# A change to a kernel

A Trainium2 kernel in Tile for eight cores. Each change is traced through the code before it is run; then its result is given, and at the end why.

## The inputs

From the reference program:

~~~python
kernel_name = 'mk_sandwich_d1_jaxref_r8_70da3d'
~~~

The reference program's inputs, by name, type and shape, before any split over the cores:

~~~text
L0_attn_x: bfloat16 [4, 512, 256]
L0_attn_Wqkv: bfloat16 [256, 768]
L0_attn_Wlr: bfloat16 [256, 12]
L0_attn_Wm: bfloat16 [256, 4]
L0_attn_bm: bfloat16 [4]
L0_attn_Ws: bfloat16 [256, 4]
L0_attn_bs: bfloat16 [4]
L0_attn_Wo: bfloat16 [256, 256]
L0_attn_w0: bfloat16 [4, 64, 64]
L0_attn_w1: bfloat16 [4, 64, 64]
L0_attn_w2: bfloat16 [4, 64, 64]
L0_attn_o_norm_g: bfloat16 [64]
L0_attn_qk_scale: bfloat16 [256, 2]
L0_attn_qk_offset: bfloat16 [256, 2]
L0_ffn_proj1: bfloat16 [1024, 256]
L0_ffn_proj1_bias: bfloat16 [1024]
L0_ffn_proj2: bfloat16 [256, 1024]
L0_ffn_proj2_bias: bfloat16 [256]
L0_ffn_gate_w: bfloat16 [256, 8]
~~~

## The kernel

This version passes the check below. Parts that the changes do not touch are left out, as marked.

~~~python
import math
import ml_dtypes
import numpy as np
import concourse.bass as bass
from concourse import mybir
F32, F16, BF16 = mybir.dt.float32, mybir.dt.float16, mybir.dt.bfloat16
ALU = mybir.AluOpType
ACT = mybir.ActivationFunctionType
AX = mybir.AxisListType
ET = mybir.EngineType
NS = [
    (4.0848, -6.8946, 2.927),
    (3.9505, -6.3029, 2.6377),
    (3.7418, -5.5913, 2.3037),
    (2.8769, -3.1427, 1.2046),
    (2.8366, -3.0525, 1.2012),
]
LR_INV = float(0.01 + np.log(-np.expm1(-0.01)))
GROUPS = [list(range(8))]
ORDER = (1, 2, 0)
SLOT = {1: 0, 2: 1, 0: 2}
US = (slice(0, 64), slice(64, 128))
def input_shard_spec():
    h = "hbm"
    return {
        "L0_attn_x": (("core_a", "core_b"), None, None),
        "L0_attn_Wlr": (None, h),
# ... lines 28 to 37 left out
class Filler:
    def __init__(self, active=30):
        self.now = 0.0
        self.queue = []
        self.active = active
        self.room = dict(a=0.0, d=0.0, p=0.0, g=0.0, c=0.0)
    def add(self, *gens):
        for g in gens:
            self.queue.append([g, self.now, None])
            self._peek(self.queue[-1])
    def push(self, g):
        self.add(g)
        return len(self.queue) - 1
    def _peek(self, e):
        e[2] = next(e[0], None)
        if e[2] is None:
            self.queue.remove(e)
            return False
        return True
    def _step(self, e):
        eng, cost = e[2][:2]
        extra = e[2][2] if len(e[2]) > 2 else 0
        e[1] = max(self.now, e[1]) + (cost + extra) / 1000 + (0.5 if eng == "p" else 0.4)
        self._peek(e)
    def slot(self, dt, a=0.45, d=0.42, p=0.4, g=0.9, c=1.0):
        for k, r in dict(a=a, d=d, p=p, g=g, c=c).items():
            self.room[k] = min(self.room[k] + r * dt * 1000, 300.0) if r else min(self.room[k], 0.0)
        for e in list(self.queue[: self.active]):
            while e in self.queue:
                if e[2][0] == "wait":
                    if not e[2][1]() or not self._peek(e):
                        break
                    continue
                eng, cost = e[2][:2]
                if e[1] > self.now or self.room[eng] <= 0:
                    break
                self.room[eng] -= cost
                self._step(e)
        self.now += dt
    def _try(self, e):
        while e in self.queue:
            if e[2][0] != "wait":
                self._step(e)
                return True
            if not e[2][1]():
                return False
            if not self._peek(e):
                return True
        return False
    def finish(self, *gens):
        idle = 0
        want = [e for g in gens for e in self.queue if e[0] is g]
        while any(e in self.queue for e in want):
            moved = False
            for e in want:
                if e in self.queue:
                    moved |= self._try(e)
            if not moved and not any([self._try(e) for e in list(self.queue)]):
                idle += 1
                assert idle < 20, "background work is stuck"
            else:
                idle = 0
            self.now += 0.2
def kernel(tc, ins, outs):
    nc = tc.nc
    pe, dve, act, pool, sp = nc.tensor, nc.vector, nc.scalar, nc.gpsimd, nc.sync
    I = {k[3:]: v[tuple(slice(None) for _ in v.shape)] for k, v in ins.items()}
# ... lines 105 to 112 left out
        for i in range(16):
            sel[b_ * 32 + i, b_ * 16 + i] = 1
    e0_np = np.zeros((128, 128))
    e0_np[0] = 1
    cen = np.full((128, 2), -1.0 / 256)
    cb_np = np.concatenate([eye, e0_np, am, sel, cen], 1).astype(ml_dtypes.bfloat16)
    ch_np = np.concatenate([eye, est] + [(b / c) * est for a, b, c in NS[1:]], 1).astype(np.float16)
    cf_np = np.concatenate([a * est for a, b, c in NS] + [np.ones((128, 64))], 1).astype(np.float32)
    cb_d = nc.inline_tensor(cb_np, name="const_b")
    ch_d = nc.inline_tensor(ch_np, name="const_h")
    cf_d = nc.inline_tensor(cf_np, name="const_f")
    def mm(o, l, r, start=True, stop=True):
        return pe.matmul(o, l, r, start=start, stop=stop)
    def mm2(o, l, r, start=True, stop=True):
        for s in US:
            mm(o[s, :], l[s, :], r[s, :], start=start, stop=stop)
    with (
        tc.sbuf_pool(name="pers", bufs=1) as P1,
        tc.sbuf_pool(name="work", bufs=3) as WK,
        tc.psum_pool(name="ps", bufs=2) as PS,
        tc.manual_schedule(engines={ET.PE, ET.DVE, ET.Activation, ET.Pool, ET.SP}),
    ):
        F = Filler()
        slot = F.slot
        xb = P1.tile([128, 4, 256], BF16, name="xb")
        wq = P1.tile([128, 2, 394], BF16, name="wq")
        ch = P1.tile([128, 448], F16, name="ch")
        cb = P1.tile([128, 578], BF16, name="cb")
        cf = P1.tile([128, 384], F32, name="cf")
        wst = P1.tile([128, 3, 64], BF16, name="wst")
        wo = P1.tile([128, 2, 256], BF16, name="wo")
        qks = P1.tile([128, 4], BF16, name="qks")
        gbc = P1.tile([128, 64], BF16, name="gbc")
        bms = P1.tile([128, 4], BF16, name="bms")
        p1T = P1.tile([128, 2, 1024], BF16, name="p1T")
        p2r = P1.tile([128, 8, 256], BF16, name="p2r")
        p2n = P1.tile([128, 2, 1024], BF16, name="p2n")
        bias = P1.tile([128, 1280], BF16, name="bias")
        halfs = P1.tile([128, 8], F32, name="halfs")
        onesc = P1.tile([128, 1], F16, name="onesc")
        bias10 = P1.tile([128, 10], F32, name="bias10")
# ... lines 154 to 171 left out
        sp.dma_start(out=xb[:, 2:4, :], in_=xsrc[:, 2:4, :])
        sp.dma_start(out=cb[:], in_=cb_d[:])
        sp.dma_start(out=qks[:, 0:2], in_=I["attn_qk_scale"])
        sp.dma_start(out=qks[:, 2:4], in_=I["attn_qk_offset"])
# ... lines 176 to 178 left out
        bI = lambda i: ch[:, 192 + (i - 1) * 64 : 192 + i * 64]
        ident_b, e0 = cb[:, 0:128], cb[:, 128:256]
        amask = cb[:, 256:512]
        selb = cb[:, 512:576]
        negc = cb[:, 576:577]
        aI = lambda i: cf[:, i * 64 : (i + 1) * 64]
        ones_f = cf[:, 320:384]
        b1r, b2r = bias[:, 0:1024], bias[:, 1024:1280]
        WTs, W1bs = [], []
        for v in range(4):
            t0 = P1.tile([128, 128], BF16, name=f"wT0_{v}")
            t2 = P1.tile([128, 128], BF16, name=f"wT2_{v}")
            t1 = P1.tile([128, 128], BF16, name=f"w1b_{v}")
            for t in (t0, t2, t1):
                (dve if v < 2 else pool).memset(t[:], 0.0)
            WTs.append({0: t0, 2: t2})
            W1bs.append(t1)
        pool.memset(halfs[:, 0:4], 0.5)
        pool.memset(halfs[:, 4:8], -0.5)
        dve.memset(bias10[:, 0:6], LR_INV)
        dve.memset(bias10[:, 6:10], 0.0)
        dve.memset(onesc[:], 1.0 / 128)
        dve.memset(bias[:], 0.0)
        sp.dma_start(out=b1r[0:1, :], in_=I["ffn_proj1_bias"].unsqueeze(0))
        sp.dma_start(out=b2r[0:1, :], in_=I["ffn_proj2_bias"].unsqueeze(0))
        sp.dma_start(out=p2n[:], in_=I["ffn_proj2"].rearrange("(b p) e -> p b e", p=128))
        for k in range(2):
            sp.dma_start_transpose(out=p1T[:, k, :], in_=I["ffn_proj1"][:, k * 128 : (k + 1) * 128])
        for b in range(8):
            sp.dma_start_transpose(out=p2r[:, b, :], in_=I["ffn_proj2"][:, b * 128 : (b + 1) * 128])
        cbank = [[PS.tile([128, 512], F32, name=f"cb{j}{i}", tag=f"c{j}{i}", bufs=1) for i in "ab"] for j in range(3)]
        banks = [0.0, 0.0]
        def chain_ps(j, i):
            return cbank[j][i][:, 0:64]
        def bank(shape, dt, name):
            return PS.tile(shape, dt, name=name, tag="m")
        def free():
            banks.append(F.now + 0.6)
        def reserve(force=False):
            if banks and (force or banks[0] <= F.now):
                banks.pop(0)
                return True
            return False
        bank_free = ("wait", reserve)
        def W(shape, dt, name):
            return WK.tile(shape, dt, name=name)
        def bc2(ap):
            return ap.rearrange("p (u d) -> p u d", u=2)
        def small_pow(dst, src, e, n, p=128):
            o = 0 if e > 0 else 4
            pool.tensor_tensor(dst, src, halfs[0:p, o : o + n], ALU.pow)
        xnT = P1.tile([128, 2, 512], F16, name="xnT")
        vraw = P1.tile([128, 4, 128], F16, name="vraw")
        smt = P1.tile([128, 4, 10], F32, name="smt")
        zkv = [P1.tile([128, 256], F16, name=f"zkv{c}") for c in range(4)]
        zT = [P1.tile([128, 2, 128], F16, name=f"zT{c}") for c in range(3)]
        qT = [P1.tile([128, 128], F16, name=f"qT{c}") for c in range(4)]
        hfk = [P1.tile([128, 2], F32, name=f"hfk{c}") for c in range(3)]
        psi = [P1.tile([128, 2], F32, name=f"psi{c}") for c in range(3)]
        lr = P1.tile([128, 4, 6], F32, name="lr")
        mmb = P1.tile([128, 4], F32, name="mmb")
        scl = P1.tile([128, 4, 2], F32, name="scl")
        kls = [[P1.tile([128, 128], F16, name=f"kl{c}_{j}") for j in range(3)] for c in range(3)]
        done = set()
        wait = lambda key: ("wait", lambda: key in done)
        mv0 = P1.tile([128, 2], F32, name="mv0")
        hr0 = P1.tile([128, 1], F32, name="hr0")
        r0 = P1.tile([128, 1], F32, name="r0")
        def project(c):
# ... lines 248 to 267 left out
            yield "a", 264
            act.activation(xnT[:, :, c * 128 : (c + 1) * 128], tp[:], ACT.Copy)
            free()
            yield bank_free
# ... lines 272 to 279 left out
            if c == 3:
                yield "a", 158
                act.activation(vraw[:, c, :], pq[:, 128:256], ACT.Copy)
                free()
                done.add(("xnT", c))
                return
            yield "a", 264
            th = W([128, 256], F16, "p_th")
            act.activation(th[:], pq[:, 0:256], ACT.Tanh, scale=0.5)
            yield "a", 158
            act.activation(vraw[:, c, :], pq[:, 128:256], ACT.Copy)
            yield "d", 335
            z = zkv[c]
# ... lines 293 to 314 left out
            yield "a", 264
            act.activation(zT[c][:], tp[:], ACT.Copy)
            free()
            done.add(("z", c))
        def first_rows():
# ... lines 320 to 327 left out
            yield "a", 264
            act.activation(xnT[:, :, 0:128], tp[:], ACT.Copy)
            free()
            yield bank_free
# ... lines 332 to 335 left out
            yield "a", 158
            act.activation(vraw[:, 0, :], pv[:], ACT.Copy)
            free()
            done.add(("xnT", 0))
        def queries(c0):
            for c in (c0, c0 + 1):
                yield wait(("xnT", c))
            yield bank_free
            pq = bank([128, 256], F32, "pqq")
# ... lines 345 to 382 left out
            for i in range(2):
                yield "a", 158
                act.activation(qT[c0 + i][:], tp[:, i, :], ACT.Copy)
                done.add(("q", c0 + i))
            free()
        def rates(c0, c1):
            for c in range(c0, c1):
                yield wait(("smt", c))
            n = c1 - c0
            T = lambda nm: W([128, n, 6], F32, f"{nm}{n}")
            zl = smt[:, c0:c1, 0:6]
            yield "d", 75
            az = T("r_az")
            dve.scalar_tensor_tensor(az[:], zl, -1.0, zl, ALU.mult, ALU.max)
            yield "a", 100
            ex = T("r_ex")
# ... lines 399 to 413 left out
            E = T("r_E")
# ... lines 415 to 423 left out
            yz = T("r_yz")
            dve.scalar_tensor_tensor(yz[:], zl, 0.0, y[:], ALU.max, ALU.add)
            yield "d", 75
            dq = T("r_dq")
# ... lines 428 to 432 left out
        def weighted(c, e="d"):
            yield wait(("lr", c))
            yield wait(("z", c))
            eng = dve if e == "d" else pool
            lw = W([128, 6], F32, "lw")
            yield "d", 75
# ... lines 439 to 444 left out
            for j, src in ((1, 128), (2, 0), (0, 0)):
                yield e, 160 if e == "d" else 330
                eng.tensor_tensor(
                    bc2(kls[c][j][:]),
# ... lines 449 to 453 left out
        def gates(c):
            yield wait(("smt", c))
            yield "d", 75
            gl = W([128, 4], F32, "gl")
# ... lines 458 to 463 left out
            dve.tensor_scalar(half[:], tms[:], 0.5, 0.5, ALU.mult, ALU.add)
            yield "d", 75
            dve.tensor_tensor(scl[:, c, :], half[:, 2:4], gl[:, 2:4], ALU.mult)
            if c in (1, 2):
                momx = W([128, 2, 64], F16, "momx")
                yield "d", 202
                dve.tensor_copy(momx[:], half[:, 0:2].unsqueeze(2).to_broadcast([128, 2, 64]))
                yield bank_free
                yield "p", 60
                pmm = bank([128, 1], F32, "pmm")
                mm(pmm[:], momx[:].rearrange("p u o -> p (u o)"), onesc[:])
                yield "d", 75
                dve.tensor_copy(mmb[:, c : c + 1], pmm[:])
                free()
            done.add(("gates", c))
        nrm = P1.tile([128, 3], F32, name="nrm")
        Wm = {j: wst[:, j, :] for j in range(3)}
        W1g = [P1.tile([128, 2, 128], BF16, name=f"w1g{v}") for v in range(4)]
        def place_T(v, j, wn):
            ta, tb = chain_ps(j, 0), chain_ps(j, 1)
            mm(ta[US[0], :], wn[US[0], :], est_h[US[0], :])
            mm(tb[US[1], :], wn[US[1], :], est_h[US[1], :])
            dve.tensor_copy(WTs[v][j][0:64, 0:64], ta[0:64, :])
            act.activation(WTs[v][j][64:128, 64:128], tb[64:128, :], ACT.Copy)
        def init_norms():
            sqs = P1.tile([128, 3], F32, name="sqs")
            for j in range(3):
                yield "a", 240
                junk = W([128, 64], F32, "junk")
                act.activation(junk[:], wst[:, j, :], ACT.Square, accum_out=sqs[:, SLOT[j] : SLOT[j] + 1])
            yield "g", 823
            small_pow(nrm[:], sqs[:], -0.5, 3)
            done.add("nrm")
        Gp, GTp = {}, {}
        def update(c, last=(), early=(), kl0=()):
            v = c % 2
            pg = [cbank[0][0][:, 0:64], cbank[1][0][:, 0:64]]
            ph, pd = cbank[0][1][:, 0:128], cbank[1][1][:, 0:128]
            for u in range(2):
                mm(pg[u], zT[c][:, 0, :], WTs[c][0][:, US[u]])
            mm(ph, zT[c][:, 0, :], WTs[c][2][:])
            mm(pd, zT[c][:, 1, :], W1bs[c][:])
            dh = W([128, 128], F16, "gdh")
            dve.tensor_copy(dh[:], pd)
            t = W([128, 128], F16, "gt")
            dve.tensor_tensor(t[:], dh[:], ph, ALU.mult)
            th = W([128, 128], F16, "gth")
            omt = W([128, 128], F16, "gomt")
            sg2 = W([128, 128], F16, "gsg")
            w = W([128, 128], F16, "gw")
            for u in range(2):
                act.activation(th[:, US[u]], pg[u], ACT.Tanh, scale=hfk[c][:, u : u + 1])
                dve.scalar_tensor_tensor(sg2[:, US[u]], th[:, US[u]], 1.0, pg[u], ALU.add, ALU.mult)
                pool.tensor_scalar(w[:, US[u]], sg2[:, US[u]], hfk[c][:, u : u + 1], -1.0, ALU.mult, ALU.add)
            act.activation(omt[:], th[:], ACT.Copy, scale=-1.0, bias=1.0)
            hid2 = W([128, 128], F16, "ghid")
            dve.tensor_tensor(hid2[:], sg2[:], ph, ALU.mult)
            if c == 0:
                F.finish(*kl0)
            dhb2 = W([128, 128], F16, "gdhb")
            dve.tensor_tensor(dhb2[:], sg2[:], dh[:], ALU.mult)
            q1 = W([128, 128], F16, "gq1")
            dve.tensor_tensor(q1[:], w[:], omt[:], ALU.mult)
            dg2 = W([128, 128], F16, "gdg")
            dve.scalar_tensor_tensor(dg2[:], q1[:], 2.0, t[:], ALU.add, ALU.mult)
            left = [dg2, kls[c][1], dhb2]
            right = [kls[c][0], hid2, kls[c][2]]
            F.now += 1.2
            F.slot(0.8, a=0.5, d=0, g=0, c=0)
            ssp = W([128, 3], F32, "ssp")
            S = {}
            gs = {}
            for j in ORDER:
                gT = chain_ps(j, 0)
                for s in US:
                    mm(gT[s, :], right[j][:, s], left[j][:, s])
                zb = P1.tile([128, 64], BF16, name=f"zb{j}_{v}")
                if c == 0:
                    dve.tensor_copy(zb[:], gT)
                else:
                    dve.scalar_tensor_tensor(zb[:], GTp[j][:], mmb[:, c : c + 1], gT, ALU.mult, ALU.add)
                junk = W([128, 64], F32, "gjunk")
                act.activation(junk[:], zb[:], ACT.Square, accum_out=ssp[:, SLOT[j] : SLOT[j] + 1])
                S[j] = dict(Z=zb)
                GTp[j] = zb
            for j in ORDER:
                pA = chain_ps(j, 0)
                mm2(pA, S[j]["Z"], S[j]["Z"])
                S[j]["A"] = W([128, 64], BF16, f"A{j}0")
                act.activation(S[j]["A"][:], pA, ACT.Copy)
            a, b, cc_ = NS[0]
            pn = cbank[1][1][:, 0:3]
            mm2(pn, ones_f, ssp)
            ss = W([128, 3], F32, "ssg")
            dve.tensor_copy(ss[:], pn)
            t1 = W([128, 3], F32, "nt")
            small_pow(t1[:], ss[:], 0.5, 3)
            ssb = W([128, 3], F32, "nssb")
            dve.tensor_scalar(ssb[:], ss[:], 1e-14, 1.0 / b, ALU.add, ALU.mult)
            for j in (2, 0, 1):
                gs[j] = chain_ps(j, 1)
                for s in US:
                    mm(gs[j][s, :], left[j][:, s], right[j][:, s])
            pBs = {}
            for j in (2, 0, 1):
                G = P1.tile([128, 64], F32, name=f"G{j}_{v}")
                if c == 0:
                    dve.tensor_copy(G[:], gs[j])
                else:
                    dve.scalar_tensor_tensor(G[:], Gp[j][:], mmb[:, c : c + 1], gs[j], ALU.mult, ALU.add)
                Gp[j] = G
                pBs[j] = chain_ps(j, 1)
                mm2(pBs[j], S[j]["A"], S[j]["A"])
            F.slot(0.5, a=0.8, d=0.5, p=0.8, g=0, c=0)
            F.slot(0.5, a=0.8, d=0.5, p=0.8, g=0, c=0)
            wb = W([128, 3], F32, "nwb")
            dve.scalar_tensor_tensor(wb[:], t1[:], 2e-7 / b, ssb[:], ALU.mult, ALU.add)
            u = W([128, 3], F32, "nu")
            dve.tensor_scalar(u[:], t1[:], 1e-7, None, ALU.add)
            bs2 = W([128, 3], F32, "bs2")
            dve.reciprocal(bs2[:], wb[:])
            s_ = W([128, 3], F32, "ns")
            dve.reciprocal(s_[:], u[:])
            sl = lambda j: slice(SLOT[j], SLOT[j] + 1)
            for j in ORDER:
                S[j]["tmp"] = W([128, 64], F32, f"tm{j}")
                dve.scalar_tensor_tensor(S[j]["tmp"][:], S[j]["A"][:], bs2[:, sl(j)], aI(0), ALU.mult, ALU.add)
                if j == 1:
                    cs4 = W([128, 3], F32, "cs4")
                    dve.scalar_tensor_tensor(cs4[:], bs2[:], cc_ / (b * b), bs2[:], ALU.mult, ALU.mult)
                S[j]["X"] = W([128, 64], F16, f"X{j}")
                act.activation(S[j]["X"][:], Gp[j][:], ACT.Copy, scale=s_[:, sl(j)])
            for j in ORDER:
                S[j]["P"] = W([128, 64], F16, f"P{j}")
                dve.scalar_tensor_tensor(
                    S[j]["P"][:], pBs[j], cs4[:, sl(j)], S[j]["tmp"][:], ALU.mult, ALU.add
                )
            F.slot(0.9, a=0.3, d=0, p=0.6)
            ssw = W([128, 3], F32, "ssw")
            wu = {}
            for i in range(5):
                a, b, cc_ = NS[i]
                gap = lambda: slot(0.2, g=0.9 if i < 4 else 0, c=1.0 if i < 3 else 0)
                if i == 3:
                    F.finish(*early)
                if i:
                    for j in ORDER:
                        Z = S[j]["Z"]
                        pA = chain_ps(j, 0)
                        mm2(pA, Z, Z)
                        A = W([128, 64], F16, f"A{j}1")
                        act.activation(A[:], pA, ACT.Copy)
                        S[j]["A"] = A
                        gap()
                    for j in ORDER:
                        A = S[j]["A"]
                        pB = chain_ps(j, 1)
                        Pm = W([128, 64], F16, f"P{j}")
                        mm2(pB, A, A, stop=False)
                        mm2(pB, A, bI(i), start=False)
                        dve.scalar_tensor_tensor(Pm[:], pB, cc_, aI(i), ALU.mult, ALU.add)
                        S[j]["P"] = Pm
                        gap()
                for j in ORDER:
                    Pm, X = S[j]["P"], S[j]["X"]
                    if i < 4:
                        pZ = chain_ps(j, 0)
                        mm2(pZ, X, Pm)
                        Z2 = W([128, 64], F16, f"Z{j}")
                        act.activation(Z2[:], pZ, ACT.Copy)
                        pX = chain_ps(j, 1)
                        mm2(pX, Pm, X)
                        X2 = W([128, 64], F16, f"X{j}")
                        dve.tensor_copy(X2[:], pX)
                        S[j]["Z"], S[j]["X"] = Z2, X2
                        gap()
                    else:
                        pX = chain_ps(j, 1)
                        mm2(pX, Pm, X)
                        wu[j] = W([128, 64], F32, f"wu{j}")
                        dve.tensor_tensor(wu[j][:], pX, Wm[j], ALU.add)
                        junk = W([128, 64], F32, "wjunk")
                        if j == 0:
                            dve.scalar_tensor_tensor(
                                junk[:], wu[j][:], 1.0, wu[j][:], ALU.mult, ALU.mult,
                                accum_out=ssw[:, SLOT[j] : SLOT[j] + 1],
                            )
                        else:
                            act.activation(junk[:], wu[j][:], ACT.Square, accum_out=ssw[:, SLOT[j] : SLOT[j] + 1])
            t3 = W([128, 3], F32, "wt3")
            small_pow(t3[:], ssw[:], 0.5, 3)
            F.slot(0.5, a=0.9, d=0.7, p=0.9, g=0, c=0)
            F.slot(0.4, a=0.9, d=0.7, p=0.9, g=0, c=0)
            u3 = W([128, 3], F32, "wu3")
            dve.scalar_tensor_tensor(u3[:], t3[:], 1e-5, nrm[:], ALU.add, ALU.mult)
            r3 = W([128, 3], F32, "wr3")
            dve.reciprocal(r3[:], u3[:])
            for gname in last:
                F.finish(gname)
            F.now += 1.3
            v1 = c + 1
            wn = {}
            for j in (0, 2):
                wn[j] = W([128, 64], BF16, f"wn{j}")
                dve.tensor_scalar(wn[j][:], wu[j][:], r3[:, sl(j)], None, ALU.mult)
            for s in US:
                pool.tensor_scalar(W1bs[v1][s, s], wu[1][s, :], r3[s, sl(1)], 0.0, ALU.mult, ALU.add)
            for j in (0, 2):
                place_T(c + 1, j, wn[j])
            done.add(("W", c + 1))
            if c < 2:
                for j in range(3):
                    m = P1.tile([128, 64], F32, name=f"wm{j}_{c}")
                    Wm[j] = m[:]
                def masters(ms=dict(Wm)):
                    for j in range(3):
                        yield "g", 180
                        pool.tensor_scalar(ms[j], wu[j][:], r3[:, sl(j)], 0.0, ALU.mult, ALU.add)
                return masters()
        att = [None] * 4
        qsc = P1.tile([128, 4], F32, name="qsc")
        aqT = P1.tile([128, 2, 512], F16, name="aqT")
        def attn_proj(c0):
            for c in (c0, c0 + 1):
                yield wait(("xnT", c))
            if c0 == 0:
                yield "d", 70
                dve.tensor_scalar(qsc[:, 0:4:2], qks[:, 0:4:2], 1.0 / math.sqrt(128.0), None, ALU.mult)
                yield "d", 70
                dve.tensor_copy(qsc[:, 1:4:2], qks[:, 1:4:2])
            cols = slice(c0 * 128, c0 * 128 + 256)
            for k in range(2):
                yield bank_free
                pa = bank([128, 256], F32, "pa")
                for kb in range(2):
                    yield "p", 213
                    mm(pa[:], wq[:, kb, k * 128 : (k + 1) * 128], xnT[:, kb, cols], start=(kb == 0), stop=(kb == 1))
                for i in range(2):
                    yield "d", 290
                    dve.tensor_scalar(
                        aqT[:, k, (c0 + i) * 128 : (c0 + i + 1) * 128], pa[:, i * 128 : (i + 1) * 128],
                        qsc[:, k : k + 1], qsc[:, 2 + k : 3 + k], ALU.mult, ALU.add,
                    )
                free()
            done.add(("aq", c0))
            done.add(("aq", c0 + 1))
        def attention(c):
            yield wait(("aq", c))
            w0 = 128 if c == 0 else 0
            yield bank_free
            yield "p", 213
            pS = bank([128, 256], F32, "pS")
            mm(pS[:, w0:256], aqT[:, 0, c * 128 : (c + 1) * 128],
               aqT[:, 1, c * 128 - 128 + w0 : (c + 1) * 128], start=True, stop=False)
            yield "p", 213
            mm(pS[:, w0:256], ident_b, amask[:, w0:256], start=False, stop=True)
            yield "d", 330
            mx = W([128, 1], F32, "amx")
            dve.tensor_reduce(mx[:], pS[:, w0:256], AX.X, ALU.max, negate=True)
            yield "a", 450
            pr = W([128, 256], F16, "apr")
            rsum = W([128, 1], F32, "ars")
            act.activation(pr[:, w0:256], pS[:, w0:256], ACT.Exp, bias=mx[:], accum_out=rsum[:])
            free()
            yield "d", 70
            ri = W([128, 1], F32, "ari")
            dve.reciprocal(ri[:], rsum[:])
            yield bank_free
            yield "p", 214
            tp = bank([128, 2, 128], F16, "atp")
            ks = [1] if c == 0 else [0, 1]
            for k in ks:
                pe.transpose(tp[:, k, :], pr[:, k * 128 : (k + 1) * 128], ident_h)
            yield "a", 264
            prT = W([128, 2, 128], F16, "aprT")
            act.activation(prT[:, ks[0] : 2, :], tp[:, ks[0] : 2, :], ACT.Copy)
            free()
            yield bank_free
            yield "p", 214
            pv = bank([128, 128], F32, "apv")
            for k in ks:
                mm(pv[:], prT[:, k, :], vraw[:, c - 1 + k, :], start=(k == ks[0]), stop=(k == 1))
            yield "a", 250
            at = P1.tile([128, 128], F32, name=f"att{c}")
            act.activation(at[:], pv[:], ACT.Copy, scale=ri[:])
            free()
            att[c] = at
            done.add(("att", c))
        rv = [P1.tile([128, 128], BF16, name=f"rv{c}") for c in range(4)]
        def ttt_out(c):
            v = c
            yield wait(("q", c))
            yield wait(("W", c))
            yield bank_free
            yield "p", 107
            tp = bank([128, 128], BF16, "w1tp")
            pe.transpose(tp[:], W1bs[v][:], ident_b)
            yield "a", 158
            act.activation(W1g[v][:, 0, :], tp[:], ACT.Copy)
            yield "d", 135
            dve.tensor_tensor(
# ... lines 765 to 768 left out
            yield "p", 214
            pg = bank([128, 256], F32, "pog")
            mm(pg[:, 0:128], WTs[v][0][:], qT[c][:])
            mm(pg[:, 128:256], WTs[v][2][:], qT[c][:])
            yield "a", 158
            th = W([128, 128], F16, "oth")
            act.activation(th[:], pg[:, 0:128], ACT.Tanh, scale=0.5)
            yield "d", 202
            sg = W([128, 128], F16, "osg")
            dve.scalar_tensor_tensor(sg[:], th[:], 1.0, pg[:, 0:128], ALU.add, ALU.mult)
            yield "d", 202
            gh = W([128, 128], F16, "ogh")
            dve.scalar_tensor_tensor(gh[:], sg[:], 0.5, pg[:, 128:256], ALU.mult, ALU.mult)
            free()
            yield bank_free
# ... lines 784 to 795 left out
            small_pow(r[:], ss[:], -0.5, 2)
            yield wait(("gates", c))
            yield wait(("att", c))
            yield "d", 70
            dve.tensor_tensor(r[:], r[:], scl[:, c, :], ALU.mult)
# ... lines 801 to 808 left out
            yield "c", 1500, 700
            with tc.collective(replica_groups=GROUPS, shared_outs=[rv[c][:]], sems=1) as cc:
                inc = cc.remote_dma_broadcast_einops(
                    rv[c][:], o[:], remote_sem=cc.sems[0], rearrange="R (S i) d -> S (R i) d"
# ... lines 813 to 815 left out
        p2T = P1.tile([128, 8, 256], F16, name="p2T")
        woc = P1.tile([128, 2, 256], F16, name="woc")
        b2c = P1.tile([128, 256], F16, name="b2c")
        def ffn_weights():
# ... lines 820 to 844 left out
            m = P1.tile([128, 8], F32, name="w_m")
# ... lines 846 to 851 left out
        xres = P1.tile([128, 2, 256], F32, name="xres")
        xr = P1.tile([128, 1024], BF16, name="xr")
        def residual():
            yield "c", 1500, 1500
            with tc.collective(replica_groups=GROUPS, shared_outs=[xr[:]], sems=1) as cc:
                inc = cc.remote_dma_broadcast_einops(
                    xr[:], xb[:].rearrange("p c e -> p (c e)"), remote_sem=cc.sems[0],
# ... lines 859 to 861 left out
            for p in range(2):
# ... lines 863 to 867 left out
                yield "a", 264
                act.activation(xres[:, p, :], px[:], ACT.Copy)
                free()
            done.add("xres")
        fin = P1.tile([128, 2, 256], BF16, name="fin")
        alls = [P1.tile([128, 8, 256], BF16, name=f"all{p}") for p in range(2)]
        oT = [P1.tile([128, 2, 2, 4, 16], BF16, name=f"oT{p}") for p in range(2)]
        def row_rstd(src):
# ... lines 876 to 885 left out
            small_pow(rs[:], ve[:], -0.5, 1)
            return mv, rs
        def receive(c):
            yield wait(("rv", c))
            yield bank_free
            yield "p", 107
            tp = bank([128, 128], BF16, "rtp")
            pe.transpose(tp[:], rv[c][:], ident_b)
            yield "d", 135
            dve.tensor_copy(oT[c // 2][:, :, c % 2, :, :], tp[:].rearrange("p (b h i) -> p h b i", b=4, h=2))
            free()
            done.add(("oT", c))
        def ffn(p):
            for key in ("weights", "xres", ("oT", 2 * p), ("oT", 2 * p + 1)):
                yield wait(key)
            yield bank_free
            py = bank([128, 256], F32, "py")
# ... lines 903 to 909 left out
            x1 = P1.tile([128, 256], F32, name=f"x1_{p}")
# ... lines 911 to 923 left out
            x2T = W([128, 2, 128], BF16, "x2T")
            act.activation(x2T[:], tp[:], ACT.Copy)
            free()
            hT = P1.tile([128, 8, 128], BF16, name=f"hT{p}")
# ... lines 928 to 951 left out
            yield "c", 1500, 1000
            with tc.collective(replica_groups=GROUPS, shared_outs=[alls[p][:]], sems=1) as cc:
                inc = cc.remote_dma_broadcast_einops(
                    alls[p][:], fin[:, p, :], remote_sem=cc.sems[0], repeat="R p f -> S p R f"
                )
                cc.wait_inc(cc.sems[0], inc, acquire=[alls[p][:]])
            dst = out.rearrange("b (c s i) e -> c b i s e", c=4, s=8)
            for c in range(2):
                for b_ in range(4):
                    (sp if p == 0 or b_ % 2 else act).dma_start(
                        out=dst[2 * p + c, b_], in_=alls[p][c * 64 + b_ * 16 : c * 64 + (b_ + 1) * 16, :, :]
                    )
        nc.scalar.preload_act_table_set("exp_and_others")
        rt0, wt0, pr1 = rates(0, 1), weighted(0), project(1)
        hs = lambda dt: slot(dt, a=0.7, d=0.7, p=0.7, g=0, c=0)
        st = W([128, 6], F32, "p_st")
        dve.bn_stats(st[:], xb[:, 0, :])
        dve.bn_aggr(mv0[:], st[:])
        xc = P1.tile([128, 256], F16, name="xc")
        dve.tensor_scalar(xc[:], xb[:, 0, :], mv0[:, 0:1], None, ALU.subtract)
        ve = P1.tile([128, 1], F32, name="ve0")
        dve.tensor_scalar(ve[:], mv0[:, 1:2], 1e-5, 4.0, ALU.add, ALU.mult)
        sd2 = P1.tile([128, 1], F32, name="sd2")
        small_pow(sd2[:], ve[:], 0.5, 1)
        xcT = P1.tile([128, 2, 128], F16, name="xcT")
        tps = [cbank[0][k][:, 0:128] for k in range(2)]
        for k in range(2):
            mm(tps[k], xc[:, k * 128 : (k + 1) * 128], ident_h)
        act.activation(xcT[:, 0, :], tps[0], ACT.Copy)
        dve.tensor_copy(xcT[:, 1, :], tps[1])
        dve.reciprocal(hr0[:], sd2[:])
        dve.tensor_scalar(r0[:], hr0[:], 2.0, None, ALU.mult)
        pqs = [cbank[1][i][:, 0:128] for i in range(2)]
        for i in range(2):
            for k in range(2):
                mm(pqs[i], xcT[:, k, :], wq[:, k, 128 + i * 128 : 256 + i * 128], start=(k == 0), stop=(k == 1))
        psm = cbank[2][0][:, 0:10]
        for k in range(2):
            mm(psm, xcT[:, k, :], wq[:, k, 384:394], start=(k == 0), stop=(k == 1))
        F.now = 4.5
        F.add(pr1)
        hs(0.3)
        th = W([128, 256], F16, "p_th")
        z = zkv[0]
        act.activation(th[:, 0:128], pqs[0], ACT.Tanh, scale=hr0[:])
        dve.scalar_tensor_tensor(z[:, 0:128], th[:, 0:128], 1.0, pqs[0], ALU.add, ALU.mult)
        act.activation(th[:, 128:256], pqs[1], ACT.Tanh, scale=hr0[:])
        dve.scalar_tensor_tensor(smt[:, 0, :], psm, r0[:], bias10[:], ALU.mult, ALU.add)
        done.add(("smt", 0))
        F.add(rt0, wt0)
        F.queue.sort(key=lambda e: e[0] is pr1)
        hs(0.2)
        sq = W([128, 128], F32, "sq0")
        act.activation(sq[:], z[:, 0:128], ACT.Square, scale=2.0)
        tps = [cbank[0][k][:, 0:128] for k in range(2)]
        mm(tps[0], z[:, 0:128], ident_h)
        hs(0.2)
        dve.scalar_tensor_tensor(z[:, 128:256], th[:, 128:256], 1.0, pqs[1], ALU.add, ALU.mult)
        mm(tps[1], z[:, 128:256], ident_h)
        ss = W([128, 2], F32, "p_ss")
        dve.tensor_reduce(ss[:], bc2(sq[:]), AX.X, ALU.add)
        t2 = W([128, 2], F32, "p_t2")
        small_pow(t2[:], ss[:], 0.5, 2)
        act.activation(zT[0][:, 0, :], tps[0], ACT.Copy)
        hs(0.2)
        act.activation(zT[0][:, 1, :], tps[1], ACT.Copy)
        hs(0.2)
        for j in (2, 0):
            place_T(0, j, wst[:, j, :])
            hs(0.2)
        for s in US:
            pool.tensor_copy(W1bs[0][s, s], wst[s, 1, :])
        hs(0.2)
        hs(0.2)
# ... lines 1026 to 1043 left out
        to = [ttt_out(c) for c in range(4)]
# ... lines 1045 to 1059 left out
~~~

## The check

Each version is built for the chip and then run in the instruction-level simulator with its race detector on. The run must end, and the outputs must be finite and agree with the reference within bounds. A version can fail by a data race, a semaphore race, a deadlock, NaN or inf, wrong values, a read of memory that it has not written, or a refusal by the build. The simulator fills memory that was never written with NaN and refuses most reads of bytes that still belong to an earlier tile. Tile gives a tile its slot at its first write; tiles of one tag take their slots in the order in which the code first writes them, while other ready work may be reordered; a deadlock over slots is found when the kernel is built.

## Change 1, to the kernel above

~~~diff
--- before.py
+++ after.py
@@ -129,7 +129,7 @@
     with (
         tc.sbuf_pool(name="pers", bufs=1) as P1,
         tc.sbuf_pool(name="work", bufs=3) as WK,
-        tc.psum_pool(name="ps", bufs=2) as PS,
+        tc.psum_pool(name="ps", bufs=4) as PS,
         tc.manual_schedule(engines={ET.PE, ET.DVE, ET.Activation, ET.Pool, ET.SP}),
     ):
         F = Filler()
@@ -206,10 +206,11 @@
             sp.dma_start_transpose(out=p1T[:, k, :], in_=I["ffn_proj1"][:, k * 128 : (k + 1) * 128])
         for b in range(8):
             sp.dma_start_transpose(out=p2r[:, b, :], in_=I["ffn_proj2"][:, b * 128 : (b + 1) * 128])
-        cbank = [[PS.tile([128, 512], F32, name=f"cb{j}{i}", tag=f"c{j}{i}", bufs=1) for i in "ab"] for j in range(3)]
-        banks = [0.0, 0.0]
-        def chain_ps(j, i):
-            return cbank[j][i][:, 0:64]
+        cbank = [PS.tile([128, 512], F32, name=f"cb{j}", tag=f"c{j}", bufs=1) for j in range(3)]
+        spare = PS.tile([128, 512], F32, name="spare", tag="c3", bufs=1)
+        banks = [0.0] * 4
+        def chain_ps(j):
+            return cbank[j][:, 0:64]
         def bank(shape, dt, name):
             return PS.tile(shape, dt, name=name, tag="m")
         def free():
@@ -480,7 +481,7 @@
         Wm = {j: wst[:, j, :] for j in range(3)}
         W1g = [P1.tile([128, 2, 128], BF16, name=f"w1g{v}") for v in range(4)]
         def place_T(v, j, wn):
-            ta, tb = chain_ps(j, 0), chain_ps(j, 1)
+            ta, tb = chain_ps(j), (cbank[1] if j == 0 else spare)[:, 0:64]
             mm(ta[US[0], :], wn[US[0], :], est_h[US[0], :])
             mm(tb[US[1], :], wn[US[1], :], est_h[US[1], :])
             dve.tensor_copy(WTs[v][j][0:64, 0:64], ta[0:64, :])
@@ -497,8 +498,8 @@
         Gp, GTp = {}, {}
         def update(c, last=(), early=(), kl0=()):
             v = c % 2
-            pg = [cbank[0][0][:, 0:64], cbank[1][0][:, 0:64]]
-            ph, pd = cbank[0][1][:, 0:128], cbank[1][1][:, 0:128]
+            pg = [cbank[0][:, 0:64], cbank[1][:, 0:64]]
+            ph, pd = cbank[2][:, 0:128], spare[:, 0:128]
             for u in range(2):
                 mm(pg[u], zT[c][:, 0, :], WTs[c][0][:, US[u]])
             mm(ph, zT[c][:, 0, :], WTs[c][2][:])
@@ -529,12 +530,12 @@
             left = [dg2, kls[c][1], dhb2]
             right = [kls[c][0], hid2, kls[c][2]]
             F.now += 1.2
-            F.slot(0.8, a=0.5, d=0, g=0, c=0)
+            F.slot(0.8, a=0.6, d=0.15, p=0.8, g=0, c=0)
             ssp = W([128, 3], F32, "ssp")
             S = {}
             gs = {}
             for j in ORDER:
-                gT = chain_ps(j, 0)
+                gT = chain_ps(j)
                 for s in US:
                     mm(gT[s, :], right[j][:, s], left[j][:, s])
                 zb = P1.tile([128, 64], BF16, name=f"zb{j}_{v}")
@@ -547,12 +548,12 @@
                 S[j] = dict(Z=zb)
                 GTp[j] = zb
             for j in ORDER:
-                pA = chain_ps(j, 0)
+                pA = chain_ps(j)
                 mm2(pA, S[j]["Z"], S[j]["Z"])
                 S[j]["A"] = W([128, 64], BF16, f"A{j}0")
                 act.activation(S[j]["A"][:], pA, ACT.Copy)
             a, b, cc_ = NS[0]
-            pn = cbank[1][1][:, 0:3]
+            pn = spare[:, 0:3]
             mm2(pn, ones_f, ssp)
             ss = W([128, 3], F32, "ssg")
             dve.tensor_copy(ss[:], pn)
@@ -560,22 +561,22 @@
             small_pow(t1[:], ss[:], 0.5, 3)
             ssb = W([128, 3], F32, "nssb")
             dve.tensor_scalar(ssb[:], ss[:], 1e-14, 1.0 / b, ALU.add, ALU.mult)
-            for j in (2, 0, 1):
-                gs[j] = chain_ps(j, 1)
+            for j in ORDER:
+                gs[j] = chain_ps(j)
                 for s in US:
                     mm(gs[j][s, :], left[j][:, s], right[j][:, s])
             pBs = {}
-            for j in (2, 0, 1):
+            for j in ORDER:
                 G = P1.tile([128, 64], F32, name=f"G{j}_{v}")
                 if c == 0:
                     dve.tensor_copy(G[:], gs[j])
                 else:
                     dve.scalar_tensor_tensor(G[:], Gp[j][:], mmb[:, c : c + 1], gs[j], ALU.mult, ALU.add)
                 Gp[j] = G
-                pBs[j] = chain_ps(j, 1)
+                pBs[j] = chain_ps(j)
                 mm2(pBs[j], S[j]["A"], S[j]["A"])
-            F.slot(0.5, a=0.8, d=0.5, p=0.8, g=0, c=0)
-            F.slot(0.5, a=0.8, d=0.5, p=0.8, g=0, c=0)
+            for _ in range(4):
+                F.slot(0.3, a=0.8, d=0.7, p=0.8, g=0, c=0)
             wb = W([128, 3], F32, "nwb")
             dve.scalar_tensor_tensor(wb[:], t1[:], 2e-7 / b, ssb[:], ALU.mult, ALU.add)
             u = W([128, 3], F32, "nu")
@@ -598,7 +599,8 @@
                 dve.scalar_tensor_tensor(
                     S[j]["P"][:], pBs[j], cs4[:, sl(j)], S[j]["tmp"][:], ALU.mult, ALU.add
                 )
-            F.slot(0.9, a=0.3, d=0, p=0.6)
+            F.slot(0.3, a=0.3, d=0.3, p=0.6)
+            F.slot(0.3, a=0.3, d=0.3, p=0.6)
             ssw = W([128, 3], F32, "ssw")
             wu = {}
             for i in range(5):
@@ -609,7 +611,7 @@
                 if i:
                     for j in ORDER:
                         Z = S[j]["Z"]
-                        pA = chain_ps(j, 0)
+                        pA = chain_ps(j)
                         mm2(pA, Z, Z)
                         A = W([128, 64], F16, f"A{j}1")
                         act.activation(A[:], pA, ACT.Copy)
@@ -617,7 +619,7 @@
                         gap()
                     for j in ORDER:
                         A = S[j]["A"]
-                        pB = chain_ps(j, 1)
+                        pB = chain_ps(j)
                         Pm = W([128, 64], F16, f"P{j}")
                         mm2(pB, A, A, stop=False)
                         mm2(pB, A, bI(i), start=False)
@@ -627,18 +629,19 @@
                 for j in ORDER:
                     Pm, X = S[j]["P"], S[j]["X"]
                     if i < 4:
-                        pZ = chain_ps(j, 0)
-                        mm2(pZ, X, Pm)
-                        Z2 = W([128, 64], F16, f"Z{j}")
-                        act.activation(Z2[:], pZ, ACT.Copy)
-                        pX = chain_ps(j, 1)
-                        mm2(pX, Pm, X)
-                        X2 = W([128, 64], F16, f"X{j}")
-                        dve.tensor_copy(X2[:], pX)
+                        pZX = cbank[j][:, 0:128].rearrange("p (t d) -> p t d", t=2)
+                        mm2(pZX[:, 0, :], X, Pm)
+                        mm2(pZX[:, 1, :], Pm, X)
+                        ZX = W([128, 2, 64], F16, f"ZX{j}")
+                        if j == 0:
+                            dve.tensor_copy(ZX[:], pZX)
+                        else:
+                            act.activation(ZX[:], pZX, ACT.Copy)
+                        Z2, X2 = ZX[:, 0, :], ZX[:, 1, :]
                         S[j]["Z"], S[j]["X"] = Z2, X2
                         gap()
                     else:
-                        pX = chain_ps(j, 1)
+                        pX = chain_ps(j)
                         mm2(pX, Pm, X)
                         wu[j] = W([128, 64], F32, f"wu{j}")
                         dve.tensor_tensor(wu[j][:], pX, Wm[j], ALU.add)
@@ -652,15 +655,15 @@
                             act.activation(junk[:], wu[j][:], ACT.Square, accum_out=ssw[:, SLOT[j] : SLOT[j] + 1])
             t3 = W([128, 3], F32, "wt3")
             small_pow(t3[:], ssw[:], 0.5, 3)
-            F.slot(0.5, a=0.9, d=0.7, p=0.9, g=0, c=0)
-            F.slot(0.4, a=0.9, d=0.7, p=0.9, g=0, c=0)
+            for _ in range(4):
+                F.slot(0.25, a=0.9, d=0.8, p=0.9, g=0, c=0)
             u3 = W([128, 3], F32, "wu3")
             dve.scalar_tensor_tensor(u3[:], t3[:], 1e-5, nrm[:], ALU.add, ALU.mult)
             r3 = W([128, 3], F32, "wr3")
             dve.reciprocal(r3[:], u3[:])
             for gname in last:
                 F.finish(gname)
-            F.now += 1.3
+            F.slot(0.3, a=0.6, d=0.5, p=0.6, g=0, c=0)
             v1 = c + 1
             wn = {}
             for j in (0, 2):
@@ -671,6 +674,9 @@
             for j in (0, 2):
                 place_T(c + 1, j, wn[j])
             done.add(("W", c + 1))
+            if c < 2:
+                F.slot(0.3, a=0.6, d=0.3, p=0.6, g=0, c=0)
+                F.slot(0.3, a=0.6, d=0.3, p=0.6, g=0, c=0)
             if c < 2:
                 for j in range(3):
                     m = P1.tile([128, 64], F32, name=f"wm{j}_{c}")
@@ -708,6 +714,7 @@
             done.add(("aq", c0))
             done.add(("aq", c0 + 1))
         def attention(c):
+            yield wait(("aq", max(c - 1, 0)))
             yield wait(("aq", c))
             w0 = 128 if c == 0 else 0
             yield bank_free
@@ -974,18 +981,18 @@
         sd2 = P1.tile([128, 1], F32, name="sd2")
         small_pow(sd2[:], ve[:], 0.5, 1)
         xcT = P1.tile([128, 2, 128], F16, name="xcT")
-        tps = [cbank[0][k][:, 0:128] for k in range(2)]
+        tps = [(cbank[0], spare)[k][:, 0:128] for k in range(2)]
         for k in range(2):
             mm(tps[k], xc[:, k * 128 : (k + 1) * 128], ident_h)
         act.activation(xcT[:, 0, :], tps[0], ACT.Copy)
         dve.tensor_copy(xcT[:, 1, :], tps[1])
         dve.reciprocal(hr0[:], sd2[:])
         dve.tensor_scalar(r0[:], hr0[:], 2.0, None, ALU.mult)
-        pqs = [cbank[1][i][:, 0:128] for i in range(2)]
+        pqs = [cbank[1 + i][:, 0:128] for i in range(2)]
         for i in range(2):
             for k in range(2):
                 mm(pqs[i], xcT[:, k, :], wq[:, k, 128 + i * 128 : 256 + i * 128], start=(k == 0), stop=(k == 1))
-        psm = cbank[2][0][:, 0:10]
+        psm = spare[:, 0:10]
         for k in range(2):
             mm(psm, xcT[:, k, :], wq[:, k, 384:394], start=(k == 0), stop=(k == 1))
         F.now = 4.5
@@ -1003,7 +1010,7 @@
         hs(0.2)
         sq = W([128, 128], F32, "sq0")
         act.activation(sq[:], z[:, 0:128], ACT.Square, scale=2.0)
-        tps = [cbank[0][k][:, 0:128] for k in range(2)]
+        tps = [(cbank[0], spare)[k][:, 0:128] for k in range(2)]
         mm(tps[0], z[:, 0:128], ident_h)
         hs(0.2)
         dve.scalar_tensor_tensor(z[:, 128:256], th[:, 128:256], 1.0, pqs[1], ALU.add, ALU.mult)
~~~

### Trace

1. Hunks in order.
 - The PSUM pool default goes from `bufs=2` to `bufs=4`.
 - Six chain banks `cbank[j][i]` become three `cbank[j]` plus `spare` (tag `c3`). `banks` becomes four zeros, and `chain_ps` loses its index `i`.
 - `place_T`: `tb` is `cbank[1]` for j=0, else `spare`.
 - `update` head: `pg` in cbank 0 and 1, `ph` in cbank 2, `pd` in `spare`; a slot with other rates.
 - `gT`, `pA`, `gs`, `pBs` all in `cbank[j]`; `pn` in `spare`; the `gs` loops follow ORDER.
 - Slots are split or retimed.
 - Iterations: Z and X products share one bank as `pZX` and one F16 tile `ZX{j}`.
 - `F.now += 1.3` becomes a slot, and two slots follow `done.add(("W", c + 1))`.
 - `attention` gets an extra wait.
 - Prologue: `tps` in cbank 0 and `spare`, `pqs` in cbank 1 and 2, `psm` in `spare`.

2. PSUM space. Each `[128, 512]` F32 tile is 2048 bytes, one bank: c0, c1, c2, c3 make 4. Tag `m` has 4 slots, and its printed tiles are at most `[128, 256]` F32, 1 KiB padded to a bank. The total is 8 of 8 banks, where it was 6 + 2. It fits exactly.

3. Prologue by hand.
 - `tps[0]` goes to cbank 0 and `tps[1]` to spare. `xcT` is evacuated from both.
 - `pqs` then accumulates in cbanks 1 and 2, two matmuls each, with start only at k=0. The groups sit in separate banks, so no start clears the other's bits.
 - `psm` writes spare after `dve.tensor_copy(xcT[:, 1, :], tps[1])` in code order, and `smt` reads it before the second `mm(tps[1], ...)`.
 - `pqs[1]` in cbank 2 is last read by the DVE line writing `z[:, 128:256]`, before `place_T(0, 2, ...)` writes cbank 2 and spare.
 - spare's third content is read by `act.activation(zT[0][:, 1, :], tps[1], ...)`, also before `place_T`.
 Each reuse follows its last reader in code order, and Tile makes the semaphores from those accesses.

4. `place_T`. For j=0, rows 0-63 of cbank 0 and rows 64-127 of cbank 1; for j=2, rows 0-63 of cbank 2 and rows 64-127 of spare. Each read covers exactly the half written: `ta[0:64, :]` and `tb[64:128, :]`. At the end of `update`, cbank 1 last held `pX` for j=1, read by the `wu` add earlier in code. Nothing unwritten is read.

5. `update` head. Does `ph` in cbank 2 survive until its last use? Readers are `t` and `hid2`. The next writer of cbank 2 is `gT` for j=2, after both. `pg[1]` in cbank 1 is read by `th` and `sg2` before `gT` for j=1, the first in ORDER. `pd` is read by `dh` long before `pn` takes spare. Closed.

6. The merged bank through the first iteration, for j=1: `gT` is written; `zb` reads; `pA` is written; `A` reads; `gs[1]` is written; `G` reads; `pBs[1]` is written; `P` reads; then `pZX`. The danger would be two live values at once. All three `gs` are written in one loop, but each in its own bank, and each `pBs[j]` comes after `G` of the same j. `pBs` must survive the four 0.3 slots: the printed background generators take only tag `m` through `bank`, so cbank stays untouched there. No overwrite.

7. `pZX` with start flags. `mm2(pZX[:, 0, :], X, Pm)` writes columns 0-63, and `mm2(pZX[:, 1, :], Pm, X)` starts again in the same bank and quadrants. The Trainium skill's PSUM page says the flag clears bits over the bank, not data, and that a second start is harmful only where the first group still accumulates. Both products are single matmuls, so columns 0-63 keep their values. The two halves of `mm2` use rows 0-63 to output 0-63 and rows 64-127 to 64-127, hence different quadrants. In i>=1, `pB` accumulates A·A then `bI(i)` with no other start on that bank between. The values hold.

8. Operands of `ZX`. `[128, 2, 64]` F16 is read as `ZX[:, 0, :]` and `ZX[:, 1, :]`, plain 64-column views, sliced by partition again in `mm2`. X and Pm are both F16. The first X is tile `X{j}`, and Z at i=0 is not used again after `A`. Per j the tag has 3 slots; trip i reads X of i-1 while writing ZX of i, so at most two are live. DVE and ACT may read PSUM and write F16 to SBUF. Legal.

9. `spare[:, 0:3]` for `pn`: each half is a start over 3 columns, and `ss` reads exactly those. `ssp` columns come from three accumulators via SLOT 0, 1, 2. Complete.

10. `attention`'s added wait. For c=2 it reads `aqT[:, 1, 128:384]`, whose columns 128-255 come from `attn_proj(0)`. Earlier only `aq` 2 was awaited; now `max(c - 1, 0)` = 1 is awaited as well. For c=0 it is repeated on 0, for c=1 it is 0, and for c=3 it is 2. This removes an emission-order hole that faster background work could open.

11. Background counters. `reserve` pops one of four entries, and `free` appends one after the last reader is emitted. So at most four `m` tiles are live in code order, matching four slots; when a fifth is written, all accessors of some earlier tile have been emitted. `reserve` demands `banks[0] <= F.now`, and both `slot` and `finish` advance `now`. No slot cycle on `m` if a freed slot is taken.

12. Work tags with `bufs=3`: can four live tiles arise? With four banks, four `attention` generators could all hold `pS`, so `amx` for the fourth could be written on DVE before the first Exp is emitted. DVE would then stall on an Exp that is later in code; if ACT first met an operation needing a DVE result queued behind that stall, a cycle would follow. For this all four must march in step. `aq` arrives in pairs, from `attn_proj(0)` and `attn_proj(2)`, and `slot` serves the queue in order, so early chunks normally lead. `ttt_out` is gated by `W` c, one per update. `project` runs as c=1 to 3 in the background, three at most. How attention is queued lies in left-out lines. The cycle stays possible, not shown.

13. Retimed slots. After `done.add(("W", c + 1))` the slots may emit a queued `ttt_out`, which reads `WTs[v]` and `W1bs[v]`, all already written in code. They precede creation of `masters`, which still gets `wu` and `r3` of the same call. `wu` has three slots per tag, one per update over three updates. What `last` and `early` contain is left out; the calls of `finish` that force those inputs are unchanged.

14. Weighing. Bank reuse, start bits, shapes and space all close on printed lines. The riskiest new access is the double start in one bank for `pZX`, closed by the fact that neither product accumulates. The remaining possible fault is a slot cycle in the 3-deep work tags under four banks, a deadlock, which needs a particular interleaving. A pass is forecast.

Verdict before the run: it passes the check (chance of passing: 73 in 100).

### Result

The version passed the check.

## Why change 1 passed

A near version read memory that it had not written, or went out of bounds:

~~~text
concourse.bass_interp.WorkerFailure: Worker process crashed during simulation: 1 (exit code 1), 2 (exit code 1), 3 (exit code 1), 4 (exit code 1), 5 (exit code 1), 6 (exit code 1), 7 (exit code 1), 8 (exit code 1)
Worker 1 raised RuntimeError: Attempt to read data for sbuf tensor aqT_232 (id: 75) accessed memory that's partially uninitialized
(The other workers' errors are in this exception's `raised`, and on stderr.)
~~~

From that version to this one:

~~~diff
--- before.py
+++ after.py
@@ -715,4 +715,5 @@
             done.add(("aq", c0 + 1))
         def attention(c):
+            yield wait(("aq", max(c - 1, 0)))
             yield wait(("aq", c))
             w0 = 128 if c == 0 else 0
~~~

The weak place is `attention(2)`. Its score matmul reads `aqT[:, 1, c * 128 - 128 + w0 : (c + 1) * 128]`, columns 128 to 383. Columns 256 to 383 come from `attn_proj(2)`, but 128 to 255 come from `attn_proj(0)`.

The generators emit instructions when the `Filler` steps them, and a read emitted before its writer has nothing to depend on. `yield wait(("aq", c))` covers only `attn_proj(2)`. The added `yield wait(("aq", max(c - 1, 0)))` waits for key 1, which `attn_proj(0)` sets after both of its `k` trips.

The near version lacks only that line, and fails on `aqT` as "partially uninitialized". The message names no instruction. Chunks 0 and 1 read only the first pair's columns and chunk 3 only the second's, each pair announced together, so `attention(2)` is the one printed reader that fits: `attn_proj(2)` had finished while columns 128 to 255 of `aqT[:, 1, :]`, which one instruction of `attn_proj(0)` writes, were still unwritten.

The kernel before the change also waited on `aq` c alone. No printed wait protected it; likely its emission order did, and the queueing lines are left out. The deciding rule comes from code and message: every chunk whose columns are read must be announced before emission.

On a chip. No chip run of this version is shown, and a pass in the simulator leaves that open.

The trace in hindsight. The forecast was right. Step 10 decided it, finding that chunk 2 needs columns 128 to 255 from `attn_proj(0)` and that the added wait supplies them; step 14 then ranked `pZX` as the riskiest access instead.

Step 8 is false at "Z at i=0 is not used again after `A`": that tile is `zb`, kept as `GTp[j]` and read by the next update. It lies in `P1` as `zb{j}_{v}`, whose `v = c % 2` gives the next update another tile, so nothing breaks.

Step 12 is false for the near version at "early chunks normally lead": its run had the second pair announced before the first was fully written. The slot cycle doubted there did not occur in this build; its queueing lines are left out, as is what `last` and `early` hold in step 13.

To carry over. When a change retimes background generators, list for each one the chunks it reads and check that a wait names every producer, neighbouring chunks included. A wait on the later chunk's key does not show that the earlier chunk has been emitted.
